# LN2 activation transposes for later FFN blocks moved from TensorE and ScalarE to DMA transposes on the sync queue

A Trainium2 kernel in raw Bass for eight cores, reviewed for correctness before it was run.

## The reference

~~~python
import numpy as np
import jax
import jax.numpy as jnp
def _softmax(x, axis=-1):
    return jax.nn.softmax(x, axis=axis)
def _gelu(x):
    return jax.nn.gelu(x, approximate=True)
def _silu(x):
    return jax.nn.silu(x)
def _sigmoid(x):
    return jax.nn.sigmoid(x)
def _layernorm(x, axis=-1, eps=1e-5):
    m = jnp.mean(x, axis=axis, keepdims=True)
    v = jnp.var(x, axis=axis, keepdims=True)
    return (x - m) / jnp.sqrt(v + eps)
def _scatter_add(tgt, idx, src, axis=0):
    return tgt.at[idx].add(src)
def _segment_sum(src, seg, n):
    return jax.ops.segment_sum(src, seg, n)
kernel_name = 'mk_seq_preln_d1_jaxref_1024_f5beac'
def setup_inputs(seed: int = 0):
    np.random.seed(seed)
    _w = jnp.asarray
    def _L0_attn_setup():
        import jax, jax.numpy as jnp
        import numpy as np
        HEADS = 16
        key = jax.random.key(seed)
        k0, k1, k2, k3 = jax.random.split(key, 4)
        B, S, E, D = (4, 2048, 1024, 64)
        return {'x': jax.random.normal(k0, (B, S, E), dtype=jnp.float32), 'Wq': jax.random.normal(k1, (E, D), dtype=jnp.float32) * E ** (-0.5), 'Wk': jax.random.normal(k2, (E, D), dtype=jnp.float32) * E ** (-0.5), 'Wv': jax.random.normal(k3, (E, D), dtype=jnp.float32) * E ** (-0.5)}
    _L0_attn_in = _L0_attn_setup()
    def _L0_ffn_setup():
        import jax, jax.numpy as jnp
        import numpy as np
        DIM = 1024
        def _reference_tuple_inner(x, W_r, W_k, W_v, mu_r, mu_k):
            B, T, C = x.shape
            x_prev = jnp.concatenate([jnp.zeros((B, 1, C), x.dtype), x[:, :-1, :]], axis=1)
            xr = mu_r * x + (1.0 - mu_r) * x_prev
            xk = mu_k * x + (1.0 - mu_k) * x_prev
            r = jax.nn.sigmoid(jnp.einsum('btc,dc->btd', xr, W_r))
            k = jnp.einsum('btc,dc->btd', xk, W_k)
            k_act = jnp.square(jax.nn.relu(k))
            out = r * jnp.einsum('btc,dc->btd', k_act, W_v)
            new_state = x[:, -1, :]
            return (out, new_state)
        key = jax.random.key(seed)
        ks = jax.random.split(key, 6)
        B, T, C = (8, 2048, DIM)
        x = jax.random.normal(ks[0], (B, T, C), dtype=jnp.float32)
        s = 1.0 / np.sqrt(C)
        W_r = jax.random.uniform(ks[1], (C, C), jnp.float32, -s, s)
        W_k = jax.random.uniform(ks[2], (C, C), jnp.float32, -s, s)
        W_v = jax.random.uniform(ks[3], (C, C), jnp.float32, -s, s)
        mu_r = jax.random.uniform(ks[4], (C,), jnp.float32)
        mu_k = jax.random.uniform(ks[5], (C,), jnp.float32)
        return {'x': x, 'W_r': W_r, 'W_k': W_k, 'W_v': W_v, 'mu_r': mu_r, 'mu_k': mu_k}
    _L0_ffn_in = _L0_ffn_setup()
    _d = {
        "L0_attn_x": _L0_attn_in["x"],
        "L0_attn_Wq": _L0_attn_in["Wq"],
        "L0_attn_Wk": _L0_attn_in["Wk"],
        "L0_attn_Wv": _L0_attn_in["Wv"],
        "L0_ffn_W_r": _L0_ffn_in["W_r"],
        "L0_ffn_W_k": _L0_ffn_in["W_k"],
        "L0_ffn_W_v": _L0_ffn_in["W_v"],
        "L0_ffn_mu_r": _L0_ffn_in["mu_r"],
        "L0_ffn_mu_k": _L0_ffn_in["mu_k"],
    }
    _x0 = _d["L0_attn_x"]
    _d["L0_attn_x"] = jax.random.normal(jax.random.fold_in(jax.random.key(seed), 1), (4, 4096, 1024), dtype=_x0.dtype)
    del _x0
    return _d
def reference(L0_attn_x, L0_attn_Wq, L0_attn_Wk, L0_attn_Wv, L0_ffn_W_r, L0_ffn_W_k, L0_ffn_W_v, L0_ffn_mu_r, L0_ffn_mu_k):
    def _L0_attn_ref(x, Wq, Wk, Wv):
        import jax, jax.numpy as jnp
        import numpy as np
        HEADS = 16
        q = x @ Wq
        k = x @ Wk
        v = x @ Wv
        att = jnp.einsum('bid,bkd->bik', q, k)
        att = jax.nn.softmax(att, axis=1)
        out = jnp.matmul(att, v)
        return jnp.tile(out, (1, 1, HEADS))
    def _L0_ffn_ref(x, W_r, W_k, W_v, mu_r, mu_k):
        import jax, jax.numpy as jnp
        import numpy as np
        DIM = 1024
        def _reference_tuple_inner(x, W_r, W_k, W_v, mu_r, mu_k):
            B, T, C = x.shape
            x_prev = jnp.concatenate([jnp.zeros((B, 1, C), x.dtype), x[:, :-1, :]], axis=1)
            xr = mu_r * x + (1.0 - mu_r) * x_prev
            xk = mu_k * x + (1.0 - mu_k) * x_prev
            r = jax.nn.sigmoid(jnp.einsum('btc,dc->btd', xr, W_r))
            k = jnp.einsum('btc,dc->btd', xk, W_k)
            k_act = jnp.square(jax.nn.relu(k))
            out = r * jnp.einsum('btc,dc->btd', k_act, W_v)
            new_state = x[:, -1, :]
            return (out, new_state)
        return _reference_tuple_inner(x, W_r, W_k, W_v, mu_r, mu_k)[0]
    x = L0_attn_x
    x = x + _L0_attn_ref(_layernorm(x, axis=-1), L0_attn_Wq, L0_attn_Wk, L0_attn_Wv)
    x = x + _L0_ffn_ref(_layernorm(x, axis=-1), L0_ffn_W_r, L0_ffn_W_k, L0_ffn_W_v, L0_ffn_mu_r, L0_ffn_mu_k)
    return x
~~~

## The kernel before

This version passed the check below.

Parts that the change does not touch are left out, as marked.

~~~python
import numpy as np
from contextlib import ExitStack
import concourse.bass as bass
import concourse.mybir as mybir
from concourse.bass_utils import run_bass_kernel_spmd
F32 = mybir.dt.float32
BF16 = mybir.dt.bfloat16
AF = mybir.ActivationFunctionType
ALU = mybir.AluOpType
AX = mybir.AxisListType
S = 4096
C = 1024
D = 64
CT = 8
KT = 32
TT = 32
TOWN = 16
EPS = 1e-5
RC = 1.0 / C
NA = 8
FBLK = [1, 2, 3, 0]
LN2SEQ = [3] + list(range(4, 16)) + [0, 1, 2]
_PROGRAM_CACHE = {}
# ... lines 24 to 51 left out
def build_program():
    nc = bass.Bass("TRN2", target_bir_lowering=False)
    x_in = nc.dram_tensor("x_in", [S, C], F32, kind="ExternalInput").ap()
    wqk_in = nc.dram_tensor("wqk_in", [128, 8 * 128], F32, kind="ExternalInput").ap()
    wv_in = nc.dram_tensor("wv_in", [128, 8 * D], F32, kind="ExternalInput").ap()
    wr_in = nc.dram_tensor("wr_in", [128, 8 * C], F32, kind="ExternalInput").ap()
    wk_in = nc.dram_tensor("wk_in", [128, 8 * C], F32, kind="ExternalInput").ap()
    wv2_in = nc.dram_tensor("wv2_in", [128, 8 * C], F32, kind="ExternalInput").ap()
    mu_in = nc.dram_tensor("mu_in", [128, 16], F32, kind="ExternalInput").ap()
    xh_in = nc.dram_tensor("xh_in", [128, 8], F32, kind="ExternalInput").ap()
    hmask_in = nc.dram_tensor("hmask_in", [128, 1], F32, kind="ExternalInput").ap()
    idsw_in = nc.dram_tensor("idsw_in", [128, 256], F32, kind="ExternalInput").ap()
    y_out = nc.dram_tensor("y_out", [2048, C], F32, kind="ExternalOutput").ap()
    groups = unit_order()
    units = [u for g in groups for u in g]
    NU = len(units)
# ... lines 68 to 74 left out
    for n, g in enumerate(groups):
        for u in g:
            e_ = len(ell_col)
            if u == g[0]:
                g_first[e_] = n
            k_ = pieces.get(u[0], 0)
            ell_col.append(8 * u[0] + k_)
            pieces[u[0]] = k_ + 1
            last_unit[u[0]] = e_
            if u[1] == 3072:
                halo_unit[u[0]] = e_
            cnt += 2 if u[2] == 1024 else 1
            ps_after.append(cnt)
    ctx = ExitStack()
    e = ctx.enter_context
    with ctx:
        idsw = e(nc.sbuf_tensor("idsw", [128, 256], BF16))
        identf = e(nc.sbuf_tensor("identf", [128, 128], F32))
        mu = e(nc.sbuf_tensor("mu", [128, 16], F32))
        hmask = e(nc.sbuf_tensor("hmask", [128, 1], F32))
        xh = e(nc.sbuf_tensor("xh", [128, 8], F32))
        onesf = e(nc.sbuf_tensor("onesf", [128, 128], F32))
        mhalf = e(nc.sbuf_tensor("mhalf", [128, 2], F32))
        dumb = e(nc.sbuf_tensor("dumb", [128, 4], F32))
        bnst = e(nc.sbuf_tensor("bnst", [128, 4, 12], F32))
        ag = e(nc.sbuf_tensor("ag", [128, TT, 2], F32))
        nmean = e(nc.sbuf_tensor("nmean", [128, TT], F32))
        vpe = e(nc.sbuf_tensor("vpe", [128, TT], F32))
        rstd = e(nc.sbuf_tensor("rstd", [128, TT], F32))
        so = e(nc.sbuf_tensor("so", [128, TOWN], F32))
        sp = e(nc.sbuf_tensor("sp", [128, TOWN], F32))
        mo = e(nc.sbuf_tensor("mo", [128, TOWN], F32))
        mean2 = e(nc.sbuf_tensor("mean2", [128, TOWN], F32))
        nmean2 = e(nc.sbuf_tensor("nmean2", [128, TOWN], F32))
        sm2 = e(nc.sbuf_tensor("sm2", [128, TOWN], F32))
        var2 = e(nc.sbuf_tensor("var2", [128, TOWN], F32))
        vpe2 = e(nc.sbuf_tensor("vpe2", [128, TOWN], F32))
        rstd2 = e(nc.sbuf_tensor("rstd2", [128, TOWN], F32))
        nmr2 = e(nc.sbuf_tensor("nmr2", [128, TOWN], F32))
        negm = e(nc.sbuf_tensor("negm", [128, KT], F32))
        ellp = e(nc.sbuf_tensor("ellp", [128, KT * 8], F32))
        ell = e(nc.sbuf_tensor("ell", [128, KT], F32))
        rell = e(nc.sbuf_tensor("rell", [128, KT], F32))
        hx = e(nc.sbuf_tensor("hx", [128, 16], F32))
        hs = e(nc.sbuf_tensor("hs", [128, 8], F32))
        hz = e(nc.sbuf_tensor("hz", [128, 8], F32))
        junkL = e(nc.sbuf_tensor("junkL", [128, 3, 1024 + KT], BF16))
        vs = e(nc.sbuf_tensor("vs", [128, KT * D], BF16))
        def opens(cms):
            return [cm.__enter__() for cm in cms]
        def closes(cms):
            for cm in reversed(cms):
                cm.__exit__(None, None, None)
        wqk_cm = [nc.sbuf_tensor("wqk", [128, 8, 128], BF16),
                  nc.sbuf_tensor("wv", [128, 8, D], BF16)]
        wqk, wv = opens(wqk_cm)
        closes(wqk_cm)
        xf_cm = [nc.sbuf_tensor("xf", [128, TOWN, D], F32)]
        xf, = [e(cm) for cm in xf_cm]
        p0_cm = [nc.sbuf_tensor("P0", [128, 16, 2048], BF16)]
        P0, = opens(p0_cm)
        closes(p0_cm)
        x1_cm = [nc.sbuf_tensor("x1", [128, TOWN, C], F32)]
        x1, = [e(cm) for cm in x1_cm]
        r1a_cm = [nc.sbuf_tensor("xst", [128, 8, C], F32),
                  nc.sbuf_tensor("zst", [128, 8, C], BF16),
                  nc.sbuf_tensor("zT", [128, 2, 8, 1024], BF16)]
        xst, zst, zT = opens(r1a_cm)
        closes(r1a_cm)
        r1b_cm = [nc.sbuf_tensor("wr", [128, 8, C], BF16),
                  nc.sbuf_tensor("wk", [128, 8, C], BF16),
                  nc.sbuf_tensor("wv2", [128, 8, C], BF16),
                  nc.sbuf_tensor("z1T", [128, 8, 1028], BF16),
                  nc.sbuf_tensor("xr", [128, 8, 512], BF16),
                  nc.sbuf_tensor("z1", [128, 2, C], BF16),
                  nc.sbuf_tensor("z1k", [128, C], BF16),
                  nc.sbuf_tensor("fill1", [128, 496], F32)]
        wr, wk, wv2, z1T, xr, z1, z1k, _f1 = [e(cm) for cm in r1b_cm]
        r2a_cm = [nc.sbuf_tensor("qk1", [128, S], BF16),
                  nc.sbuf_tensor("qk2", [128, S], BF16),
                  nc.sbuf_tensor("Prot", [128, 4, 2048], BF16),
                  nc.sbuf_tensor("junk", [128, 3, 1024], BF16),
                  nc.sbuf_tensor("vT", [128, 2, 512], BF16),
                  nc.sbuf_tensor("v_sb", [128, 4, 2, 4, D], BF16)]
        qk1, qk2, Prot, junk, vT, v_sb = opens(r2a_cm)
        closes(r2a_cm)
        r2b_cm = [nc.sbuf_tensor("dxk", [128, 2, 8, 512], BF16),
                  nc.sbuf_tensor("rr", [128, 4, C], BF16),
                  nc.sbuf_tensor("ka", [128, 8, 512], BF16),
                  nc.sbuf_tensor("tmp", [128, C], F32),
                  nc.sbuf_tensor("out_tok", [128, TOWN, D], F32),
                  nc.sbuf_tensor("rl", [128, 2, 1024], BF16)]
# ... lines 167 to 169 left out
        F = [e(nc.psum_tensor(f"F{i}", [128, 1024], F32)) for i in range(3)]
        tb_cm = [nc.psum_tensor(f"tb{i}", [128, 8, 128], BF16) for i in range(2)]
        tb = opens(tb_cm)
        closes(tb_cm)
        tf_cm = [nc.psum_tensor(f"tf{i}", [128, 512], F32) for i in range(2)]
        tf = opens(tf_cm)
        closes(tf_cm)
        acc = e(nc.psum_tensor("acc", [128, 1024], F32))
        sem = lambda name: e(nc.semaphore(name))
        D_ID = sem("D_ID")
        D_WQK = sem("D_WQK")
        D_WV = sem("D_WV")
        D_C = sem("D_C")
        D_X = [sem(f"D_X{s}") for s in range(8)]
        D_R = [sem(f"D_R{t}") for t in range(TOWN)]
        D_WR = sem("D_WR")
        D_WK = sem("D_WK")
        D_WV2 = sem("D_WV2")
        D_Y = sem("D_Y")
        V_C = sem("V_C")
        V_ST = sem("V_ST")
        G_ST = sem("G_ST")
        G_Z = sem("G_Z")
        P_T = sem("P_T")
        A_T = sem("A_T")
        V_T = sem("V_T")
        P_QK = sem("P_QK")
        V_QK = sem("V_QK")
        P_SW = sem("P_SW")
        V_SW = sem("V_SW")
        P_V = sem("P_V")
        V_V = sem("V_V")
        P_VT = sem("P_VT")
        V_VT = sem("V_VT")
        P_MX = sem("P_MX")
        V_MX = sem("V_MX")
        P_S = sem("P_S")
        A_EXP = sem("A_EXP")
        V_VS = sem("V_VS")
        P_O = sem("P_O")
        A_OT = sem("A_OT")
        V_OT = sem("V_OT")
        P_OTT = sem("P_OTT")
        A_TOK = sem("A_TOK")
        V_XF = sem("V_XF")
# ... lines 215 to 217 left out
        V_NM = sem("V_NM")
        A_SD = sem("A_SD")
        A_Z1 = sem("A_Z1")
        P_T2 = sem("P_T2")
        A_T2 = sem("A_T2")
        G_C0 = sem("G_C0")
        V_D = sem("V_D")
        V_XR = sem("V_XR")
        V_XK = sem("V_XK")
        P_R = sem("P_R")
        A_SIG = sem("A_SIG")
        P_K = sem("P_K")
        A_RL = sem("A_RL")
        A_KA = sem("A_KA")
        P_F = sem("P_F")
        V_TMP = sem("V_TMP")
        V_Y = sem("V_Y")
        P_H = sem("P_H")
        V_H = sem("V_H")
        G_H = sem("G_H")
        block = e(nc.Block())
        def own_p(kt):
            return P0[:, kt, :] if kt < 16 else Prot[:, kt % 4, :]
        def wait_t(eng, i):
            if i < NA:
                eng.wait_ge(A_T, i + 1)
            else:
                eng.wait_ge(V_T, i - NA + 1)
        def t_bank(i):
            n, j = i // 4, i % 4
            if n == 0:
                return j % 2
            if j < 2:
                return n % 2
            return 1 if j == 2 or n % 2 == 0 else 0
        def vkt(kt):
            return v_sb[:, kt // 8, (kt // 4) % 2, kt % 4, :]
        c_blk = lambda q: 1 + 512 * (FBLK[q] % 2)
        xr_n = lambda q, j: min(j + 1, 3) if q == 0 else 2 * q + 2 + j // 2
        LN2GRP = [(3, 8), (8, 16), (0, 3)]
        ln2_grp = lambda t_: 0 if 3 <= t_ < 8 else 1 if t_ >= 8 else 2
        x1_n = lambda q, j: 2 + 4 * q + j
        @block.sync
        def _(sy):
            for i in range(TT):
                if i >= 8:
                    sy.wait_ge(G_Z, i - 7)
                sy.dma_start(out=xst[:, i % 8, :],
                             in_=x_in[i * 128:(i + 1) * 128, :]).then_inc(D_X[i % 8], 16)
                if i == 7:
                    sy.dma_start(out=identf[:, :], in_=idsw_in[:, 0:128]).then_inc(D_C, 16)
                    sy.dma_start(out=mu[:, :], in_=mu_in).then_inc(D_C, 16)
                    sy.dma_start(out=hmask[:, :], in_=hmask_in).then_inc(D_C, 16)
                    sy.dma_start(out=xh[:, :], in_=xh_in).then_inc(D_C, 16)
            for t_ in range(TOWN):
                sy.wait_ge(P_O, 4 * (t_ + 1))
                sy.dma_start(out=x1[:, t_, :],
                             in_=x_in[t_ * 128:(t_ + 1) * 128, :]).then_inc(D_R[t_], 16)
            for q in range(4):
                for j in range(4):
                    t_ = 4 * FBLK[q] + j
                    for h in range(2 if 4 * q + j == 15 else 1):
                        cs = slice(512 * h, 512 * h + 512) if 4 * q + j == 15 else slice(0, C)
                        sy.wait_ge(V_Y, 4 * q + j + 1 + h)
                        sy.dma_start(out=y_out[t_ * 128:(t_ + 1) * 128, cs],
                                     in_=x1[:, t_, cs]).then_inc(D_Y, 16)
            sy.wait_ge(D_Y, 16 * (TOWN + 1))
        @block.gpsimd
        def _(g):
            g.dma_start(out=idsw[:, :], in_=idsw_in).then_inc(D_ID, 16)
            g.dma_start(out=wqk[:, :, :].rearrange("p a b -> p (a b)"),
                        in_=wqk_in).then_inc(D_WQK, 16)
            g.wait_ge(V_C, 2)
            for h in range(TT // 2):
                a = 2 * h
                g.wait_ge(V_ST, 3 * (a + 2))
                g.tensor_scalar(nmean[:, a:a + 2], ag[:, a:a + 2, 0], -1.0, None,
                                ALU.mult).then_inc(G_ST, 1)
                g.tensor_scalar(vpe[:, a:a + 2], ag[:, a:a + 2, 1], EPS, None,
                                ALU.add).then_inc(G_ST, 1)
                g.wait_ge(G_ST, 3 * h + 2)
# ... lines 299 to 313 left out
                        in_=wr_in).then_inc(D_WR, 16)
            g.dma_start(out=wk[:, :, :].rearrange("p a b -> p (a b)"),
                        in_=wk_in).then_inc(D_WK, 16)
            g.dma_start(out=wv2[:, :, :].rearrange("p a b -> p (a b)"),
                        in_=wv2_in).then_inc(D_WV2, 16)
            for i in (1, 2):
                a, b = LN2GRP[i]
                g.wait_ge(V_ST2, 11 * i + 11)
                g.wait_ge(R_ST2, i)
                g.tensor_tensor(rstd2[:, a:b], vpe2[:, a:b],
                                bass.AP(mhalf, 0, [[2, 128], [0, b - a]]),
                                ALU.pow).then_inc(R_ST2, 1)
            g.wait_ge(A_T2, 5)
            g.wait_ge(V_XK, 1)
            g.tensor_copy(z1T[:, :, 0:1], z1T[:, :, 1024:1025]).then_inc(G_C0, 1)
            g.wait_ge(V_H, 7)
            g.tensor_tensor(hs[:, 4:5], hs[:, 3:4], mhalf[:, 0:1], ALU.pow).then_inc(G_H, 1)
        @block.vector
        def _(v):
            v.memset(mhalf[:, :], -0.5).then_inc(V_C, 1)
            v.memset(onesf[:, :], 1.0).then_inc(V_C, 1)
            v.memset(dumb[:, :], 0.0).then_inc(V_C, 1)
            def stats(i):
                s = i % 4
                v.wait_ge(D_X[i % 8], 16 * (i // 8 + 1))
                v.bn_stats(bnst[:, s, 0:6], xst[:, i % 8, 0:512]).then_inc(V_ST, 1)
                v.bn_stats(bnst[:, s, 6:12], xst[:, i % 8, 512:1024]).then_inc(V_ST, 1)
                v.wait_ge(V_ST, 3 * i + 2)
                v.bn_aggr(ag[:, i, :], bnst[:, s, :]).then_inc(V_ST, 1)
            def t_evac(i):
                v.wait_ge(P_T, i + 1)
                sc = i // 8
                if i % 8 == 0 and sc >= 2:
                    v.wait_ge(P_QK, 2 * (sc - 2) + 2)
                    v.wait_ge(P_V, 2 * (sc - 2) + 2)
                v.tensor_copy(zT[:, sc % 2, :, (i % 8) * 128:(i % 8 + 1) * 128],
                              tb[t_bank(i)][:, :, :]).then_inc(V_T, 1)
            def qk_evac(n):
                v.wait_ge(P_QK, n + 1)
# ... lines 353 to 359 left out
            def vt_evac(sc):
                v.wait_ge(P_VT, sc + 1)
                v.tensor_copy(v_sb[:, sc, :, :, :],
                              tb[0][:, 0:4, :].rearrange("p m (h d) -> p h m d", d=D)
                              ).then_inc(V_VT, 1)
            def mx(n):
# ... lines 366 to 369 left out
            def body(n):
# ... lines 371 to 378 left out
                qk_evac(n)
                if n < 7 and 4 * n + 4 >= NA:
                    t_evac(4 * n + 4)
                sw_evac(n)
                if n < 7 and 4 * n + 5 >= NA:
                    t_evac(4 * n + 5)
                mx(n)
# ... lines 386 to 394 left out
            vt_evac(3)
            def x_fold(t_):
                v.wait_ge(D_R[t_], 16)
                v.reduce_sum(xf[:, t_, :], x1[:, t_, :].rearrange("p (j d) -> p d j", d=D),
                             axis=AX.X).then_inc(V_XF, 1)
            for kt in range(KT):
# ... lines 401 to 406 left out
                v.tensor_scalar(vs[:, kt * D:(kt + 1) * D], vkt(kt),
                                rell[:, kt:kt + 1], None, ALU.mult).then_inc(V_VS, 1)
                if 16 <= kt < 31:
                    x_fold(kt - 16)
# ... lines 411 to 414 left out
            def ln2_x1(s):
                t_ = LN2SEQ[s]
                v.tensor_tensor(
                    x1[:, t_, :], x1[:, t_, :],
                    bass.AP(out_tok, t_ * D, [[TOWN * D, 128], [0, 16], [1, D]]),
                    ALU.add).then_inc(V_X1, 1)
            def ln2_stats(i):
# ... lines 422 to 430 left out
                v.wait_ge(V_ST2, n + 1)
                v.tensor_scalar(mo[:, a:b], so[:, a:b], 1.0 / D, None,
                                ALU.mult).then_inc(V_ST2, 1)
                v.wait_ge(V_ST2, n + 2)
# ... lines 435 to 447 left out
                v.tensor_tensor(sm2[:, a:b], sm2[:, a:b], mo[:, a:b],
                                ALU.mult).then_inc(V_ST2, 1)
                v.tensor_scalar(nmean2[:, a:b], mean2[:, a:b], -1.0, None,
                                ALU.mult).then_inc(V_ST2, 1)
                v.wait_ge(V_ST2, n + 9)
                v.scalar_tensor_tensor(vpe2[:, a:b], var2[:, a:b], EPS, sm2[:, a:b],
                                       ALU.add, ALU.subtract).then_inc(V_ST2, 1)
            def ln2_shift(i):
# ... lines 456 to 460 left out
                v.tensor_tensor(nmr2[:, a:b], nmean2[:, a:b], rstd2[:, a:b],
                                ALU.mult).then_inc(V_NM, 1)
            def mix_d(c0, w, o, q, n_d):
                v.tensor_tensor(dxk[:, q % 2, :, o:o + w], z1T[:, :, c0:c0 + w],
                                z1T[:, :, c0 - 1:c0 + w - 1], ALU.subtract).then_inc(V_D, 1)
                v.wait_ge(V_D, n_d)
            def mix_r(c0, w, o, q):
                for ct in range(CT):
                    ins = v.scalar_tensor_tensor(
                        xr[:, ct, o:o + w], dxk[:, q % 2, ct, o:o + w], mu[:, ct:ct + 1],
                        z1T[:, ct, c0 - 1:c0 + w - 1], ALU.mult, ALU.add)
                ins.then_inc(V_XR, 1)
            def mix_k(q):
                c0 = c_blk(q)
                v.wait_ge(V_XR, xr_n(q, 3))
                for ct in range(CT):
                    ins = v.scalar_tensor_tensor(
                        dxk[:, q % 2, ct, :], dxk[:, q % 2, ct, :], mu[:, 8 + ct:9 + ct],
                        z1T[:, ct, c0 - 1:c0 + 511], ALU.mult, ALU.add)
                ins.then_inc(V_XK, 1)
            v.wait_ge(A_TOK, 1)
            ln2_x1(0)
# ... lines 483 to 488 left out
            v.wait_ge(D_C, 64)
            v.wait_ge(A_T2, 2)
            mix_d(c_blk(0), 128, 0, 0, 1)
            mix_r(c_blk(0), 128, 0, 0)
            v.wait_ge(A_T2, 3)
            mix_d(c_blk(0) + 128, 128, 128, 0, 2)
            mix_r(c_blk(0) + 128, 128, 128, 0)
            v.wait_ge(A_T2, 5)
            mix_d(c_blk(0) + 256, 256, 256, 0, 3)
            mix_r(c_blk(0) + 256, 256, 256, 0)
            for q in range(4):
                mix_k(q)
                if q == 1:
# ... lines 502 to 506 left out
                    v.wait_ge(V_H, 4)
                    v.tensor_scalar(hs[:, 5:7], hs[:, 0:2], RC, None,
                                    ALU.mult).then_inc(V_H, 1)
                    v.wait_ge(V_H, 5)
# ... lines 511 to 520 left out
                    ln2_x1(7)
                    ln2_x1(8)
                    ln2_stats(2)
                    ln2_shift(2)
                if q == 1:
                    for s in range(9, 13):
                        ln2_x1(s)
                if q == 2:
                    for s in range(13, 16):
                        ln2_x1(s)
                    v.wait_ge(G_H, 1)
                    v.tensor_scalar(hz[:, :], hx[:, 0:8], hs[:, 5:6], hs[:, 4:5],
                                    ALU.subtract, ALU.mult).then_inc(V_H, 1)
                    v.wait_ge(V_H, 8)
                    v.tensor_scalar(z1T[:, :, 0], hz[:, :], hmask[:, 0:1], None,
                                    ALU.mult).then_inc(V_H, 1)
                    v.wait_ge(V_H, 9)
                if q < 3:
                    if q == 0:
                        v.wait_ge(G_C0, 1)
                    if q >= 1:
                        v.wait_ge(P_K, 4 * q)
                    for h in range(2):
                        c0 = c_blk(q + 1) + 256 * h
                        v.wait_ge(A_T2, x1_n(q + 1, 2 * h + 1))
                        mix_d(c0, 256, 256 * h, q + 1, 4 + 2 * q + h)
                        v.wait_ge(P_R, 4 * q + 2 * h + 2)
                        mix_r(c0, 256, 256 * h, q + 1)
                for j in range(4):
                    t_ = 4 * FBLK[q] + j
                    v.wait_ge(P_F, 4 * q + j + 1)
                    v.wait_ge(A_SIG, 4 * q + j + 1)
                    if q or j:
                        v.wait_ge(V_Y, 4 * q + j)
                    if 4 * q + j < 15:
                        v.tensor_tensor(tmp[:, :], F[(8 + j) % 3][:, :], rr[:, j, :],
                                        ALU.mult).then_inc(V_TMP, 1)
                        v.wait_ge(V_TMP, 4 * q + j + 1)
                        v.tensor_tensor(x1[:, t_, :], x1[:, t_, :], tmp[:, :],
                                        ALU.add).then_inc(V_Y, 1)
                    else:
                        for h in range(2):
                            cs = slice(512 * h, 512 * h + 512)
# ... lines 564 to 566 left out
                            v.wait_ge(V_TMP, 16 + h)
                            v.tensor_tensor(x1[:, t_, cs], x1[:, t_, cs], tmp[:, cs],
                                            ALU.add).then_inc(V_Y, 1)
                    if q == 0 and j == 0:
                        v.wait_ge(P_H, 2)
                        v.tensor_copy(hs[:, 7:8], tf[0][:, 0:1]).then_inc(V_H, 1)
                        v.wait_ge(V_H, 1)
                        v.tensor_scalar(hx[:, 0:8], xh[:, :], hs[:, 7:8], None,
                                        ALU.add).then_inc(V_H, 1)
                        v.wait_ge(V_H, 2)
# ... lines 577 to 579 left out
        def _(t):
            ident = idsw[:, 0:128]
            swap = idsw[:, 128:256]
            def T(i):
                j, n = i % 4, i // 4
                t.wait_ge(G_Z, i + 1)
                if j == 1 and n >= 1:
                    wait_t(t, i - 1)
                if j == 2:
                    if n == 0:
                        wait_t(t, i - 2)
                    elif n % 2 == 0:
                        t.wait_ge(V_MX, n)
                    else:
                        wait_t(t, i - 1)
                if j == 3:
                    if n == 0:
                        wait_t(t, i - 2)
                    elif n % 2 == 0:
                        wait_t(t, i - 1)
                    else:
                        t.wait_ge(V_MX, n)
                for ct in range(CT):
                    ins = t.transpose(tb[t_bank(i)][:, ct, :],
                                      zst[:, i % 8, ct * 128:(ct + 1) * 128], ident)
                ins.then_inc(P_T, 1)
            def QK(n):
                wait_t(t, 4 * n + 3)
                if n >= 2 and n % 2 == 0:
                    t.wait_ge(V_VT, n // 2)
                for ct in range(CT):
                    ins = t.matmul(tf[n % 2][:, :], wqk[:, ct, :],
                                   zT[:, (n // 2) % 2, ct, (n % 2) * 512:(n % 2 + 1) * 512],
                                   start=(ct == 0), stop=(ct == CT - 1),
                                   skip_group_check=True)
                ins.then_inc(P_QK, 1)
# ... lines 616 to 619 left out
            def VP(sc):
                wait_t(t, min(8 * sc + 9, TT - 1))
                for ct in range(CT):
                    for h in range(2):
                        ins = t.matmul(tf[0][64 * h:64 * h + 64, :], wv[:, ct, :],
                                       zT[:, sc % 2, ct, h * 512:(h + 1) * 512],
                                       start=(ct == 0), stop=(ct == CT - 1),
                                       skip_group_check=True, tile_position=(0, 64 * h))
                        if ct == CT - 1:
                            ins.then_inc(P_V, 1)
            def VT(sc):
                t.wait_ge(V_V, sc + 1)
                for m in range(4):
                    ins = t.transpose(tb[0][:, m, :],
                                      vT[:, sc % 2, m * 128:(m + 1) * 128], ident)
                ins.then_inc(P_VT, 1)
# ... lines 636 to 677 left out
            for n in range(8):
                T(4 * n + 2)
                scores(n, 0)
                if n >= 2 and n % 2 == 0:
                    VT(n // 2 - 1)
                    scores(n, 1)
# ... lines 684 to 707 left out
            while nxt < NU:
                fill(nxt)
                if done < KT and last_unit[done] + 4 <= nxt:
                    out_mm(done)
                    done += 1
# ... lines 713 to 715 left out
            t.wait_ge(A_EXP, NU)
            t.wait_ge(D_C, 64)
            for j in range(8):
                if j == 0:
                    t.wait_ge(A_OT, 1)
                if j == 4:
                    t.wait_ge(V_OT, 1)
                ins = t.transpose(F[0][:, j * 128:(j + 1) * 128],
                                  outT[:, j * 128:(j + 1) * 128], identf[:, :])
                if j % 4 == 3:
                    ins.then_inc(P_OTT, 1)
            def T2(s):
                if s >= 2:
                    t.wait_ge(A_T2, s - 1)
                if s < 16:
                    t.wait_ge(A_Z1, s + 1)
                for ct in range(CT):
                    src = (z1k[:, ct * 128:(ct + 1) * 128] if s in (0, 16)
                           else z1[:, s % 2, ct * 128:(ct + 1) * 128])
                    ins = t.transpose(tb[s % 2][:, ct, :], src, ident)
                ins.then_inc(P_T2, 1)
            def R(q, j):
                t.wait_ge(V_XR, xr_n(q, j))
                if q == 0 and j == 0:
                    t.wait_ge(D_WR, 16)
                    t.wait_ge(A_TOK, 2)
                if j < 3 and q >= 1:
                    t.wait_ge(V_TMP, 4 * (q - 1) + j + 2)
                if j == 3:
                    t.wait_ge(A_RL, 4 * q + 2)
                f = F[j % 3] if j < 3 else F[1]
                for ct in range(CT):
                    for hh in range(2):
                        ins = t.matmul(f[:, hh * 512:(hh + 1) * 512],
                                       xr[:, ct, j * 128:(j + 1) * 128],
                                       wr[:, ct, hh * 512:(hh + 1) * 512],
                                       start=(ct == 0), stop=(ct == CT - 1),
                                       skip_group_check=True)
                ins.then_inc(P_R, 1)
            def K(q, k_):
                t.wait_ge(V_XK, q + 1)
                if q == 0 and k_ == 0:
                    t.wait_ge(D_WK, 16)
                if k_ < 3:
                    t.wait_ge(A_SIG, 4 * q + k_ + 1)
                else:
                    t.wait_ge(A_RL, 4 * q + 1)
                for dd in range(2):
                    dt = 2 * k_ + dd
                    for ct in range(CT):
                        ins = t.matmul(F[k_ % 3][:, dd * 512:(dd + 1) * 512],
                                       wk[:, ct, dt * 128:(dt + 1) * 128],
                                       dxk[:, q % 2, ct, :],
                                       start=(ct == 0), stop=(ct == CT - 1),
                                       skip_group_check=True)
                ins.then_inc(P_K, 1)
            def V(q, j):
# ... lines 773 to 779 left out
                if j == 2:
                    t.wait_ge(A_SIG, 4 * q + 4)
                if j == 3:
                    t.wait_ge(V_TMP, 4 * q + 1)
                last = 4 * q + j == 15
                for i in range(16):
                    dt, hh = (i % 8, i // 8) if last else (i // 2, i % 2)
                    ins = t.matmul(F[(8 + j) % 3][:, hh * 512:(hh + 1) * 512],
                                   ka[:, dt, j * 128:(j + 1) * 128],
                                   wv2[:, dt, hh * 512:(hh + 1) * 512],
                                   start=(dt == 0), stop=(dt == CT - 1),
                                   skip_group_check=True)
                    if i == 15 or last and i == 7:
                        ins.then_inc(P_F, 1)
            for s in range(5):
                T2(s)
            R(0, 0)
            R(0, 1)
            R(0, 2)
            for q in range(4):
                if q >= 1:
                    R(q, 0)
                    R(q, 1)
                    R(q, 2)
                for k_ in range(4):
                    K(q, k_)
                    if q < 3 and k_ >= 1:
                        T2(x1_n(q + 1, k_ - 1) - 1)
                R(q, 3)
                if q < 3:
                    T2(x1_n(q + 1, 3) - 1)
                V(q, 0)
                if q == 0:
                    t.wait_ge(A_T2, 9)
                    for kt in range(KT):
                        for h in range(2):
                            ins = t.matmul(tf[0][64 * h:64 * h + 64, 0:1],
                                           vs[:, kt * D:(kt + 1) * D],
                                           junkL[:, halo_unit[kt] % 3, 1054 - kt:1055 - kt],
                                           start=(kt == 0), stop=(kt == KT - 1),
                                           skip_group_check=True,
                                           tile_position=(0, 64 * h))
                            if kt == KT - 1:
                                ins.then_inc(P_H, 1)
                V(q, 1)
                V(q, 2)
                V(q, 3)
                if q == 0:
# ... lines 828 to 832 left out
        def _(sc):
            sc.wait_ge(V_C, 3)
            sc.activation(dumb[:, 1:2], dumb[:, 0:1], AF.Exp)
            def t_evac(i):
                sc.wait_ge(P_T, i + 1)
                sc.activation(zT[:, i // 8, :, (i % 8) * 128:(i % 8 + 1) * 128],
                              tb[t_bank(i)][:, :, :], AF.Copy).then_inc(A_T, 1)
            def exps(u_):
                kt, i0, w = units[u_]
                if u_ in g_first:
                    sc.wait_ge(V_MX, g_first[u_] + 1)
                if i0 == 0 and kt >= 20:
                    sc.wait_ge(P_O, 4 * (kt - 3))
                if i0 < 2048:
                    dst = own_p(kt)[:, i0:i0 + w]
                elif i0 == 2048:
                    dst = junk[:, u_ % 3, :]
                else:
                    dst = junkL[:, u_ % 3, 31 - kt:31 - kt + 1024]
                sc.wait_ge(P_S, ps_after[u_])
# ... lines 853 to 861 left out
            sc.wait_ge(P_O, 4 * KT)
            sc.activation(outT[:, 0:512], acc[:, 0:512], AF.Copy).then_inc(A_OT, 1)
            sc.activation(dumb[:, 2:3], dumb[:, 0:1], AF.Sqrt)
            for h in range(2):
                sc.wait_ge(P_OTT, h + 1)
                sc.activation(
                    out_tok[:, :, :].rearrange("p (h j) d -> p h j d",
                                               h=2)[:, :, 4 * h:4 * h + 4, :],
                    F[0][:, 512 * h:512 * h + 512].rearrange("p (j h d) -> p h j d", h=2, d=D),
                    AF.Copy).then_inc(A_TOK, 1)
            def ln2_apply(s):
                t_ = LN2SEQ[s]
                sc.wait_ge(V_X1, s + 1)
                sc.wait_ge(V_NM, ln2_grp(t_) + 1)
                if s >= 3:
                    sc.wait_ge(P_T2, s - 1)
                sc.activation(z1k[:, :] if s == 0 else z1[:, s % 2, :], x1[:, t_, :],
                              AF.Identity,
                              bias=nmr2[:, t_:t_ + 1],
                              scale=rstd2[:, t_:t_ + 1]).then_inc(A_Z1, 1)
            def t2_evac(s):
                t_ = LN2SEQ[s] if s < 16 else 3
                c0 = 1 + 128 * (t_ % 8)
                sc.wait_ge(P_T2, s + 1)
                if s >= 5:
                    sc.wait_ge(V_XK, (s - 1) // 4)
                if s == 0:
                    sc.activation(z1T[:, :, 512:513], tb[0][:, :, 127:128],
                                  AF.Copy).then_inc(A_T2, 1)
                else:
                    sc.activation(z1T[:, :, c0:c0 + 128], tb[s % 2][:, :, :],
                                  AF.Copy).then_inc(A_T2, 1)
            def sig(q, j):
                sc.wait_ge(P_R, 4 * q + j + 1)
                if q >= 1:
                    sc.wait_ge(V_TMP, 4 * (q - 1) + j + 1)
                f = F[j % 3] if j < 3 else F[1]
                sc.activation(rr[:, j, :], f[:, :], AF.Sigmoid).then_inc(A_SIG, 1)
            def relu_sq(q, k_):
                sc.wait_ge(P_K, 4 * q + k_ + 1)
                sc.activation(rl[:, k_ % 2, :], F[k_ % 3][:, :], AF.Relu).then_inc(A_RL, 1)
                if q >= 1 and k_ == 0:
                    sc.wait_ge(P_F, 4 * q)
                sc.wait_ge(A_RL, 4 * q + k_ + 1)
                sc.activation(ka[:, 2 * k_:2 * k_ + 2, :].rearrange("p a b -> p (a b)"),
                              rl[:, k_ % 2, :], AF.Square).then_inc(A_KA, 1)
            sc.wait_ge(V_ST2, 11)
            sc.activation(vpe2[:, 3:8], vpe2[:, 3:8], AF.Sqrt).then_inc(A_SD, 1)
            ln2_apply(0)
            ln2_apply(1)
            t2_evac(0)
            ln2_apply(2)
            t2_evac(1)
            ln2_apply(3)
            t2_evac(2)
            ln2_apply(4)
            t2_evac(3)
            t2_evac(4)
            sig(0, 0)
            sig(0, 1)
            sig(0, 2)
            for q in range(4):
                if q >= 1:
                    sig(q, 0)
                    sig(q, 1)
                    sig(q, 2)
                nx = [x1_n(q + 1, j) - 1 for j in range(4)] if q < 3 else []
                if nx:
                    ln2_apply(nx[0])
                relu_sq(q, 0)
                if nx:
                    ln2_apply(nx[1])
                relu_sq(q, 1)
                if nx:
                    t2_evac(nx[0])
                    ln2_apply(nx[2])
                relu_sq(q, 2)
                if nx:
                    t2_evac(nx[1])
                    if nx[3] < 16:
                        ln2_apply(nx[3])
                relu_sq(q, 3)
                if nx:
                    t2_evac(nx[2])
                sig(q, 3)
                if nx:
                    t2_evac(nx[3])
    return nc
def kernel(L0_attn_x, L0_attn_Wq, L0_attn_Wk, L0_attn_Wv,
           L0_ffn_W_r, L0_ffn_W_k, L0_ffn_W_v, L0_ffn_mu_r, L0_ffn_mu_k):
    x = np.ascontiguousarray(np.asarray(L0_attn_x, dtype=np.float32))
    Wq = np.asarray(L0_attn_Wq, dtype=np.float32)
    Wk = np.asarray(L0_attn_Wk, dtype=np.float32)
    Wv = np.asarray(L0_attn_Wv, dtype=np.float32)
    Wr = np.asarray(L0_ffn_W_r, dtype=np.float32)
    Wkf = np.asarray(L0_ffn_W_k, dtype=np.float32)
    Wvf = np.asarray(L0_ffn_W_v, dtype=np.float32)
    mur = np.asarray(L0_ffn_mu_r, dtype=np.float32)
    muk = np.asarray(L0_ffn_mu_k, dtype=np.float32)
    def rows(w):
        n = w.shape[1]
# ... lines 963 to 995 left out
~~~

## The change

The FFN input tiles after the first block are now transposed into `z1T` by `dma_start_transpose` on the sync queue. This replaces eight PE transposes and one ScalarE evacuation per tile, freeing PE and ACT time inside the FFN loop. `z1T` is padded to 1040 columns with data starting at column 16, so every DMA destination is 32-byte aligned and the halo token sits in column 15. Two alternating semaphores, `D_T2[s % 2]`, tell ACT when a `z1` slot is free and tell VectorE when a transposed tile has landed.

~~~diff
--- before.py
+++ after.py
@@ -143,13 +143,13 @@
         closes(r1a_cm)
         r1b_cm = [nc.sbuf_tensor("wr", [128, 8, C], BF16),
                   nc.sbuf_tensor("wk", [128, 8, C], BF16),
                   nc.sbuf_tensor("wv2", [128, 8, C], BF16),
-                  nc.sbuf_tensor("z1T", [128, 8, 1028], BF16),
+                  nc.sbuf_tensor("z1T", [128, 8, 1040], BF16),
                   nc.sbuf_tensor("xr", [128, 8, 512], BF16),
                   nc.sbuf_tensor("z1", [128, 2, C], BF16),
                   nc.sbuf_tensor("z1k", [128, C], BF16),
-                  nc.sbuf_tensor("fill1", [128, 496], F32)]
+                  nc.sbuf_tensor("fill1", [128, 448], F32)]
         wr, wk, wv2, z1T, xr, z1, z1k, _f1 = [e(cm) for cm in r1b_cm]
         r2a_cm = [nc.sbuf_tensor("qk1", [128, S], BF16),
                   nc.sbuf_tensor("qk2", [128, S], BF16),
                   nc.sbuf_tensor("Prot", [128, 4, 2048], BF16),
@@ -184,8 +184,9 @@
         D_R = [sem(f"D_R{t}") for t in range(TOWN)]
         D_WR = sem("D_WR")
         D_WK = sem("D_WK")
         D_WV2 = sem("D_WV2")
+        D_T2 = [sem(f"D_T2{i}") for i in range(2)]
         D_Y = sem("D_Y")
         V_C = sem("V_C")
         V_ST = sem("V_ST")
         G_ST = sem("G_ST")
@@ -251,13 +252,15 @@
                 return n % 2
             return 1 if j == 2 or n % 2 == 0 else 0
         def vkt(kt):
             return v_sb[:, kt // 8, (kt // 4) % 2, kt % 4, :]
-        c_blk = lambda q: 1 + 512 * (FBLK[q] % 2)
+        c_blk = lambda q: 16 + 512 * (FBLK[q] % 2)
         xr_n = lambda q, j: min(j + 1, 3) if q == 0 else 2 * q + 2 + j // 2
         LN2GRP = [(3, 8), (8, 16), (0, 3)]
         ln2_grp = lambda t_: 0 if 3 <= t_ < 8 else 1 if t_ >= 8 else 2
         x1_n = lambda q, j: 2 + 4 * q + j
+        NP2 = 5
+        t2_n = lambda s: 16 * ((s - NP2) // 2 + 1)
         @block.sync
         def _(sy):
             for i in range(TT):
                 if i >= 8:
@@ -273,8 +276,20 @@
                 sy.wait_ge(P_O, 4 * (t_ + 1))
                 sy.dma_start(out=x1[:, t_, :],
                              in_=x_in[t_ * 128:(t_ + 1) * 128, :]).then_inc(D_R[t_], 16)
             for q in range(4):
+                if q < 3:
+                    for j in range(4):
+                        s = x1_n(q + 1, j) - 1
+                        t_ = LN2SEQ[s] if s < 16 else 3
+                        c0 = 16 + 128 * (t_ % 8)
+                        if s < 16:
+                            sy.wait_ge(A_Z1, s + 1)
+                        sy.wait_ge(V_XK, q)
+                        sy.dma_start_transpose(
+                            out=z1T[:, :, c0:c0 + 128],
+                            in_=z1[:, s % 2, :] if s < 16 else z1k[:, :]
+                            ).then_inc(D_T2[s % 2], 16)
                 for j in range(4):
                     t_ = 4 * FBLK[q] + j
                     for h in range(2 if 4 * q + j == 15 else 1):
                         cs = slice(512 * h, 512 * h + 512) if 4 * q + j == 15 else slice(0, C)
@@ -324,9 +339,9 @@
                                 bass.AP(mhalf, 0, [[2, 128], [0, b - a]]),
                                 ALU.pow).then_inc(R_ST2, 1)
             g.wait_ge(A_T2, 5)
             g.wait_ge(V_XK, 1)
-            g.tensor_copy(z1T[:, :, 0:1], z1T[:, :, 1024:1025]).then_inc(G_C0, 1)
+            g.tensor_copy(z1T[:, :, 15:16], z1T[:, :, 1039:1040]).then_inc(G_C0, 1)
             g.wait_ge(V_H, 7)
             g.tensor_tensor(hs[:, 4:5], hs[:, 3:4], mhalf[:, 0:1], ALU.pow).then_inc(G_H, 1)
         @block.vector
         def _(v):
@@ -531,9 +546,9 @@
                     v.wait_ge(G_H, 1)
                     v.tensor_scalar(hz[:, :], hx[:, 0:8], hs[:, 5:6], hs[:, 4:5],
                                     ALU.subtract, ALU.mult).then_inc(V_H, 1)
                     v.wait_ge(V_H, 8)
-                    v.tensor_scalar(z1T[:, :, 0], hz[:, :], hmask[:, 0:1], None,
+                    v.tensor_scalar(z1T[:, :, 15], hz[:, :], hmask[:, 0:1], None,
                                     ALU.mult).then_inc(V_H, 1)
                     v.wait_ge(V_H, 9)
                 if q < 3:
                     if q == 0:
@@ -541,9 +556,10 @@
                     if q >= 1:
                         v.wait_ge(P_K, 4 * q)
                     for h in range(2):
                         c0 = c_blk(q + 1) + 256 * h
-                        v.wait_ge(A_T2, x1_n(q + 1, 2 * h + 1))
+                        for s in (x1_n(q + 1, 2 * h) - 1, x1_n(q + 1, 2 * h + 1) - 1):
+                            v.wait_ge(D_T2[s % 2], t2_n(s))
                         mix_d(c0, 256, 256 * h, q + 1, 4 + 2 * q + h)
                         v.wait_ge(P_R, 4 * q + 2 * h + 2)
                         mix_r(c0, 256, 256 * h, q + 1)
                 for j in range(4):
@@ -726,12 +742,11 @@
                     ins.then_inc(P_OTT, 1)
             def T2(s):
                 if s >= 2:
                     t.wait_ge(A_T2, s - 1)
-                if s < 16:
-                    t.wait_ge(A_Z1, s + 1)
+                t.wait_ge(A_Z1, s + 1)
                 for ct in range(CT):
-                    src = (z1k[:, ct * 128:(ct + 1) * 128] if s in (0, 16)
+                    src = (z1k[:, ct * 128:(ct + 1) * 128] if s == 0
                            else z1[:, s % 2, ct * 128:(ct + 1) * 128])
                     ins = t.transpose(tb[s % 2][:, ct, :], src, ident)
                 ins.then_inc(P_T2, 1)
             def R(q, j):
@@ -790,9 +805,9 @@
                                    start=(dt == 0), stop=(dt == CT - 1),
                                    skip_group_check=True)
                     if i == 15 or last and i == 7:
                         ins.then_inc(P_F, 1)
-            for s in range(5):
+            for s in range(NP2):
                 T2(s)
             R(0, 0)
             R(0, 1)
             R(0, 2)
@@ -802,16 +817,12 @@
                     R(q, 1)
                     R(q, 2)
                 for k_ in range(4):
                     K(q, k_)
-                    if q < 3 and k_ >= 1:
-                        T2(x1_n(q + 1, k_ - 1) - 1)
                 R(q, 3)
-                if q < 3:
-                    T2(x1_n(q + 1, 3) - 1)
                 V(q, 0)
                 if q == 0:
-                    t.wait_ge(A_T2, 9)
+                    t.wait_ge(A_T2, NP2)
                     for kt in range(KT):
                         for h in range(2):
                             ins = t.matmul(tf[0][64 * h:64 * h + 64, 0:1],
                                            vs[:, kt * D:(kt + 1) * D],
@@ -872,22 +883,21 @@
             def ln2_apply(s):
                 t_ = LN2SEQ[s]
                 sc.wait_ge(V_X1, s + 1)
                 sc.wait_ge(V_NM, ln2_grp(t_) + 1)
-                if s >= 3:
+                if 3 <= s < NP2 + 2:
                     sc.wait_ge(P_T2, s - 1)
+                elif s >= NP2 + 2:
+                    sc.wait_ge(D_T2[s % 2], t2_n(s - 2))
                 sc.activation(z1k[:, :] if s == 0 else z1[:, s % 2, :], x1[:, t_, :],
                               AF.Identity,
                               bias=nmr2[:, t_:t_ + 1],
                               scale=rstd2[:, t_:t_ + 1]).then_inc(A_Z1, 1)
             def t2_evac(s):
-                t_ = LN2SEQ[s] if s < 16 else 3
-                c0 = 1 + 128 * (t_ % 8)
+                c0 = 16 + 128 * (LN2SEQ[s] % 8)
                 sc.wait_ge(P_T2, s + 1)
-                if s >= 5:
-                    sc.wait_ge(V_XK, (s - 1) // 4)
                 if s == 0:
-                    sc.activation(z1T[:, :, 512:513], tb[0][:, :, 127:128],
+                    sc.activation(z1T[:, :, 527:528], tb[0][:, :, 127:128],
                                   AF.Copy).then_inc(A_T2, 1)
                 else:
                     sc.activation(z1T[:, :, c0:c0 + 128], tb[s % 2][:, :, :],
                                   AF.Copy).then_inc(A_T2, 1)
@@ -932,21 +942,14 @@
                 if nx:
                     ln2_apply(nx[1])
                 relu_sq(q, 1)
                 if nx:
-                    t2_evac(nx[0])
                     ln2_apply(nx[2])
                 relu_sq(q, 2)
-                if nx:
-                    t2_evac(nx[1])
-                    if nx[3] < 16:
-                        ln2_apply(nx[3])
+                if nx and nx[3] < 16:
+                    ln2_apply(nx[3])
                 relu_sq(q, 3)
-                if nx:
-                    t2_evac(nx[2])
                 sig(q, 3)
-                if nx:
-                    t2_evac(nx[3])
     return nc
 def kernel(L0_attn_x, L0_attn_Wq, L0_attn_Wk, L0_attn_Wv,
            L0_ffn_W_r, L0_ffn_W_k, L0_ffn_W_v, L0_ffn_mu_r, L0_ffn_mu_k):
     x = np.ascontiguousarray(np.asarray(L0_attn_x, dtype=np.float32))
~~~

## The check

The check is the build for the chip, then a run in the instruction-level simulator with its race detector on. The run must end, and the outputs must be finite and agree with the reference within bounds. The ways it can end:

A. it passes
B. a data race: two accesses to the same memory (SBUF, PSUM or DRAM) that nothing orders, a PSUM bank conflict among them
C. a semaphore race: a wait that different increments can meet, or an increment or clear that is not ordered with a wait and can change what the wait sees
D. deadlock or hang: instructions wait on each other for ever, whether the build finds the cycle, the simulator stops, or the run times out
E. NaN or inf turns up in an output or on the way
F. wrong values: finite, but they differ from the reference by more than the check allows
G. a read of memory that was never written or still holds another tile's data, or an access out of bounds
H. the build refuses the kernel: no space, an operand or instruction that the hardware rules do not allow, or a check of the builder such as low-precision accumulation
I. the chip stops the program with an error

## The review, before the run

**Indices and space.** `z1T` grows by 192 bytes per partition and `fill1` shrinks by 192, so the region keeps its size. Data columns are 16..1039. The halo columns become 15 and 527, and every producer and reader moved with them: `c_blk`, the gpsimd copy 1039→15, the `hz` write and `t2_evac(0)`. A `z1T` row is 2080 bytes (65×32) and `c0` is a multiple of 16 bf16, which meets the 32-byte alignment the Trainium skill's DMA page asks of transposes. The dtype is 2 bytes, the queue is HWDGE, and only SP transposes, so no two transpose streams overlap.

**z1 slots.** `ln2_apply(5)` and `(6)` wait `P_T2` 4 and 5, which are `T2(3)` and `T2(4)`. From s=7 on, ACT waits `D_T2[s % 2], t2_n(s - 2)`, the DMA that read the same slot. `z1k` is written once and never overwritten. Safe.

**z1T overwrite.** `sy.wait_ge(V_XK, q)` is one lower than the old wait.
- The target half was last read by block q-1, so q suffices except at column 527, the halo of blocks q=0 and q=2, and at column 1039, which the gpsimd copy reads.
- s=8 writes 400..527. Its `A_Z1` 9 comes after `relu_sq(0,2)`, hence after `P_K` 3 and `V_XK` 1. Safe.
- s=16 issues after sync passes `A_Z1` 16, which follows `relu_sq(2,1)`, hence `V_XK` 3. Safe.
- s=12 overwrites column 1039 after `mix_k(1)`, which follows `G_C0`. Safe.

**x1.** VectorE's final add follows its `D_T2` waits, which follow ACT's reads of the tile. Safe.

**PSUM.** The halo matmul into `tf[0]` now waits `A_T2` 5, the last evacuation of `tb[0]`. Safe.

**Deadlock.** Sync issues s=5..8, then stores block 0, then issues s=9..12. VectorE reaches `V_Y` 4 needing only s=5..8, and needs s=9..12 only in the next trip. The same holds at q=2. No cycle found.

**D_T2 counts.** The odd semaphore carries s=5,7,9,11,13,15 at 16..96. The even one carries s=6,8,10,12,14,16 at 16..96. `t2_n` gives exactly these totals. The intermediate waits are sound only if the next DMA on a semaphore cannot increment until the previous one has finished.
- For s=7..15 this holds: the DMA waits `A_Z1` s+1, and `ln2_apply(s)` has already waited for DMA s-2.
- For s=16 it does not. There is no `ln2_apply(16)`, and `if s < 16: sy.wait_ge(A_Z1, s + 1)` skips the wait.
- The last `A_Z1` value sync waited for is 16. `ln2_apply(15)` waited `D_T2[1] >= 80`, which covers s=13, not s=14.
- PE never waits on `D_T2`. VectorE's wait for s=14 orders nothing ahead of s=16's issue.

So s=14 and s=16 may both be in flight on `D_T2[0]`, starting from 64. VectorE's `v.wait_ge(D_T2[s % 2], t2_n(s))` with s=14 needs 80. Increments from s=16 can help reach 80 before s=14's columns 144..271 have landed.

The Trainium skill's DMA page says completion is not FIFO per issuing engine and describes this shared-semaphore hazard. Sharing the SP queue is therefore no defence. The rest of the kernel avoids it with `D_R` per tile and `D_X` per slot. `D_C` and `D_Y` are awaited only at their totals.

**Least trusted place:** the s=16 transpose on `D_T2[0]`, followed by the form of the DMA transpose itself (SBUF source [128,1024] into a strided [128,8,128] output), which the builder could refuse or lay out differently. If same-queue completions count as ordered, the kernel passes. A detector could also report the hazard as a data race on `z1T`.

Chances: A 24%, B 10%, C 48%, D 3%, E 1%, F 4%, G 1%, H 8%, I 1%.

Forecast: C

## The result

The version failed with a semaphore race.

~~~text
SemaphoreRace: SP (I-188) increments semaphore 131:D_T20 from 80 to 96 and is not ordered after DVE (I-1159)'s wait for it >= 80, which can be met by SP (I-183) (incremented it to 80) and also by this update: on hardware the wait may pass after either.
~~~

## The repair

A later version passed the same check. Against the failing version:

~~~diff
--- before.py
+++ after.py
@@ -278,18 +278,20 @@
                              in_=x_in[t_ * 128:(t_ + 1) * 128, :]).then_inc(D_R[t_], 16)
             for q in range(4):
                 if q < 3:
                     for j in range(4):
                         s = x1_n(q + 1, j) - 1
                         t_ = LN2SEQ[s] if s < 16 else 3
                         c0 = 16 + 128 * (t_ % 8)
                         if s < 16:
                             sy.wait_ge(A_Z1, s + 1)
+                        else:
+                            sy.wait_ge(D_T2[s % 2], t2_n(s - 2))
                         sy.wait_ge(V_XK, q)
                         sy.dma_start_transpose(
                             out=z1T[:, :, c0:c0 + 128],
                             in_=z1[:, s % 2, :] if s < 16 else z1k[:, :]
                             ).then_inc(D_T2[s % 2], 16)
                 for j in range(4):
                     t_ = 4 * FBLK[q] + j
                     for h in range(2 if 4 * q + j == 15 else 1):
                         cs = slice(512 * h, 512 * h + 512) if 4 * q + j == 15 else slice(0, C)
~~~

## Why

The fault is in sync's block of transposes, in the guard around the wait:

`if s < 16:`
`    sy.wait_ge(A_Z1, s + 1)`

Tile s=16 is the re-use of `z1k`. It has no `ln2_apply(16)`, so the guard leaves it with no wait of its own on ACT.

**Counts on `D_T2[0]`.** The even tiles 6, 8, 10, 12, 14 and 16 each add 16, which gives 16, 32, 48, 64, 80 and 96. `t2_n(14)` is 16·((14−5)//2+1) = 80, and `t2_n(16)` is 96. In the trip q=2, VectorE's h=0 waits for s=13 and s=14, so `v.wait_ge(D_T2[s % 2], t2_n(s))` asks `D_T2[0] >= 80`. The tool's values match: one SP update takes `D_T20` to 80 and the next goes from 80 to 96.

The SP numbers fit too. From the s=14 DMA, sync's code has two waits, the s=15 DMA, one wait and the s=16 DMA. That is five instructions on, and I-183 to I-188 is five.

**Why earlier tiles hold.** For s=7..15, sync waits for `A_Z1` s+1. That increment comes from `ln2_apply(s)`, which has first waited `sc.wait_ge(D_T2[s % 2], t2_n(s - 2))`. So the next DMA on a semaphore starts only after the previous one is complete. The first tiles, 5 and 6, have no predecessor.

**Why s=16 does not.** Before it, sync has passed `A_Z1` 16. That covers s=13 through `ln2_apply(15)`'s wait on `D_T2[1]`. The remaining `sy.wait_ge(V_XK, q)` says nothing about s=14. Both DMAs can be in flight on `D_T2[0]`, and increments from s=16 can help the value reach 80. Issue order on one queue does not count as an order of completions.

In the version before, the same `s < 16` exemption was harmless. The PE transposes and ACT evacuations counted `P_T2` and `A_T2` in order.

**Repair.** The added branch makes sync wait `D_T2[0] >= t2_n(14)` = 80 before it issues s=16:

`else:`
`    sy.wait_ge(D_T2[s % 2], t2_n(s - 2))`

Only the DMAs up to s=14 can bring the value to 80, so VectorE's wait now has one meaning. The s=16 update is still not placed after VectorE's wait itself, but it is placed after the value that the wait needs. This is the order that tiles 7..15 already had through ACT. It is a cure, since each `D_T2` semaphore now has one DMA in flight at a time for every tile. It cannot deadlock, because s=14 stands earlier in sync's own code.

The repair changes nothing else. The padding of `z1T`, the shift to column 16, the halo columns, the `V_XK` wait and the dropped PE and ACT work all remain in the version that passed.

The run does not show whether the failing version would also have produced wrong values in the simulator. The time the extra wait costs on the sync queue is not shown either.

## On a chip

Yes, it could do harm: VectorE could read `z1T` columns 144..271 before tile 14 of the sequence has fully landed, and mix in values of an earlier tile, giving finite wrong outputs. This rests on the Trainium skill's page on DMA, which says completions are not FIFO per issuing engine and reports stale reads when two DMAs in flight share a semaphore; no chip run is shown.

## The review in hindsight

The review was right in both letter and place. The deciding step was to ask, for each tile, what holds the next DMA on the same semaphore back until the previous one has finished, instead of stopping at totals that agree. It found the chain for s=7..15 through `ln2_apply(s)`, and then saw that "There is no `ln2_apply(16)`, and `if s < 16: sy.wait_ge(A_Z1, s + 1)` skips the wait."

It also checked what sync had already waited for: `ln2_apply(15)` covers s=13 on the other semaphore, not s=14. The values it predicted, a wait for 80 that increments from s=16 can help to meet, are those in the tool's message.

Its open question, whether completions on one queue would count as ordered, was settled by the run: they do not. Its other doubt, that the builder might refuse the form of the transpose, was not borne out, since the repaired version keeps the same DMA form and passes. No real flaw is to be named.

## What to carry to other kernels

When DMAs replace in-order engine work, any semaphore with intermediate waits needs, for each such wait, a proof that the next DMA beyond its count starts only after the ones that the wait counts have completed. Being on the same queue is not that proof, and neither are totals that add up. Check the first and last trips and every `if` that skips a wait, because the order between DMAs can hang on a wait that was put there for a buffer, as it does here for s=7..15. With a few semaphores taken in rotation, compare each DMA with the previous one on its own semaphore, not with the previous one issued.
